# A change to a kernel

A Trainium2 kernel in raw Bass. Each change is traced through the code before it is run; then its result is given, and at the end why.

## The inputs

From the reference program:

~~~python
kernel_name = 'mk_early_fusion_embed_d1_tok_img768_r4_804004'
~~~

The reference program's inputs, by name, type and shape:

~~~text
x: float32 [64, 3, 64, 64]
x_txt: int32 [64, 77]
mask_BS_i1_0: int32 [64, 77]
pos_BS: int32 [64, 77]
mask_BS_i0_1: int32 [64, 77]
itok_BS_0_3: int32 [64, 77]
itok_BS_0_9: int32 [64, 77]
L0_tok_W: float32 [192, 768]
L0_tok_b: float32 [192]
L0_txt_W_word: float32 [30522, 192]
L0_txt_W_type: float32 [2, 192]
L0_txt_W_pos: float32 [128, 192]
L0_txt_W_match_ent: float32 [2, 192]
L0_txt_W_sf_ent: float32 [4, 192]
L0_txt_W_match_tok: float32 [2, 192]
L0_txt_W_sf_tok: float32 [4, 192]
L0_txt_W_etype: float32 [10, 192]
L0_txt_W_atype_ent: float32 [2, 192]
L0_txt_W_amatch: float32 [4, 192]
L0_txt_ln_gamma: float32 [192]
L0_txt_ln_beta: float32 [192]
L0_attn_w_qkv: float32 [192, 768]
L0_attn_temp: float32 [12, 1]
L0_attn_w_out: float32 [768, 192]
L0_attn_b_out: float32 [192]
L0_ffn_P: float32 [8, 192, 16]
L0_ffn_C: float32 [8, 64, 16]
L0_ffn_W1: float32 [8, 64, 16, 32]
L0_ffn_b1: float32 [8, 64, 32]
L0_ffn_W2: float32 [8, 64, 32, 16]
L0_ffn_b2: float32 [8, 64, 16]
L0_ffn_G1: float32 [128, 64]
L0_ffn_g1b: float32 [64]
L0_ffn_G2: float32 [64, 192]
L0_ffn_g2b: float32 [192]
~~~

## The kernel

This version passes the check below. Parts that the changes do not touch are left out, as marked.

~~~python
from contextlib import ExitStack
import numpy as np
import concourse.bass as bass
from concourse import mybir
from concourse.alu_op_type import AluOpType as ALU
ACT = mybir.ActivationFunctionType
AX = mybir.AxisListType
F32 = mybir.dt.float32
BF16 = mybir.dt.bfloat16
I32 = mybir.dt.int32
B = 64
NI, NT = 16, 77
N = NI + NT
TOK = B * N
D = 192
D1 = D - 128
KIN = 768
KC = KIN // 128
JJ = 11
TT = 112
SMALL = 26
HEADS, DH = 12, 64
INNER = HEADS * DH
CH = INNER // 128
UB = 4
UT = UB * N
ST = 124
SUB = UT // ST
UNITS = B // UB
S, R, M, H, G = 8, 16, 64, 32, 64
E = S * M
TN = 496
TILES = TOK // TN
TSUB = TN // ST
EB, KH = M // 16, H // 8
PAIRS = S // 2
BLOCKS = 2 * EB
QUADS = BLOCKS * PAIRS
ZP = [0, 0, 0, 1, 1, 2]
WP = [0, 1, 2, 0, 1, 0]
ZROWS = 6 * R + 3
SENTINEL = -3.0e38
LATE = 28200
ARENA = 38300
CHOSEN = 3.0e38
EPS_TXT, EPS_LN = 1e-12, 1e-5
POOL_QUADS = [q for q in range(QUADS) if q % 8 == 4]
DVE_QUADS = QUADS - len(POOL_QUADS)
AHEAD = 4
OUT1_AT, OUT2_AT = 8, (11, 13)
def wait(eng, sem, value):
    if isinstance(value, int) and value <= 0:
        return
    eng.wait_ge(sem, value)
def dve_gated(tile, quad):
    return DVE_QUADS * tile + sum(q not in POOL_QUADS for q in range(quad + 1))
def pool_quads(tile, quad):
    return len(POOL_QUADS) * tile + sum(q <= quad for q in POOL_QUADS)
def build(nc, t):
    with ExitStack() as ctx:
        def sem(name):
            return ctx.enter_context(nc.semaphore(name))
        def sb(name, shape, dt=F32):
            return ctx.enter_context(nc.sbuf_tensor(name, shape, dt))
        h0 = nc.dram_tensor("h0_scratch", (TOK, D), F32, kind="Internal").ap()
        h1d = nc.dram_tensor("h1_scratch", (TOK, D), F32, kind="Internal").ap()
        zq = nc.dram_tensor("z_parts", (3, S * R, TOK), BF16, kind="Internal").ap()
        bq = nc.dram_tensor("bias_codes", (S * R, TOK), F32, kind="Internal").ap()
        gq = nc.dram_tensor("gate_parts", (3, E, TOK), BF16, kind="Internal").ap()
        ident = sb("ident", [128, 128])
        w1s = sb("w1_stack", [ZROWS, E * H], BF16)
        w2p = sb("w2_pad", [128, S * 16, 32])
        b2p = sb("b2_pad", [128, PAIRS, 3, 32], BF16)
        sel = sb("sel", [128, 128], BF16)
        g1w = sb("g1w", [128, G])
        g1b = sb("g1b", [G, 1])
        g2w = sb("g2w", [G + 1, D])
        arena = sb("arena", [128, ARENA])
        class Carver:
            def __init__(self, start=0, end=ARENA):
                self.at, self.end = start, end
            def __call__(self, rows, shape, dt=F32):
                words = int(np.prod(shape)) * (2 if dt == BF16 else 4)
                words = -(-words // 4)
                ap = arena[0:rows, self.at:self.at + words]
                self.at += words
                assert self.at <= self.end, self.at
                if dt != F32:
                    ap = ap.bitcast(dt)
                if len(shape) > 1:
                    names = "abcd"[:len(shape)]
                    ap = ap.rearrange(f"p ({' '.join(names)}) -> p {' '.join(names)}",
                                      **{n: k for n, k in zip(names, shape)})
                return ap
        banks = [ctx.enter_context(nc.psum_tensor(f"bank{i}", [128, 512], F32)) for i in range(2)]
        pair0 = ctx.enter_context(nc.psum_tensor("pair0", [128, 2, 512], F32))
        pair1 = ctx.enter_context(nc.psum_tensor("pair1", [128, 2, 512], F32))
        banks += [ctx.enter_context(nc.psum_tensor(f"bank{i}", [128, 512], F32)) for i in range(6, 8)]
# ... lines 99 to 201 left out
        hid = c3(128, [4, KH, TN])
        gated = c3(128, [2, PAIRS, KH, TN])
        comb = c3(128, [TN])
        gcopy = c3(128, [TN])
# ... lines 206 to 264 left out
        s_gb, s_gat = sem("gates_spread"), sem("hidden_gated")
# ... lines 266 to 268 left out
        def wait_apart(eng, *waits):
            held = [(sm, v if isinstance(v, int) else eng.to_reg(v)) for sm, v in waits]
            if any(not isinstance(v, int) for _, v in held):
                eng.wait_ge(s_const, 1)
            for sm, v in held:
                wait(eng, sm, v)
        gate_banks, code_bank, out_bank = banks[0:2], banks[3], banks[2]
        def gt_bank(s):
            return (banks[0], banks[1], pair1[:, 1])[s]
        def chunk(s, block, k):
            return (s * EB + block) * KH + k
        h0_b = h0.rearrange("(b n) d -> b n d", b=B)
# ... lines 281 to 291 left out
        s_gc, s_pg = sem("gates_copied"), sem("hidden_gated_by_pool")
        def stage1_over(eng):
            eng.wait_ge(s_todma[0], 64 * 6)
            eng.wait_ge(s_todma[1], 64 * 5)
            eng.wait_ge(s_idma[0], 16 * 4)
            eng.wait_ge(s_idma[1], 16 * 4)
            eng.wait_ge(s_ws, 2)
            eng.wait_ge(s_bc, 3)
            eng.wait_ge(s_w2c, 1)
        def has(u):
            return not isinstance(u, int) or 0 <= u < UNITS
        def stage2_over(eng):
            eng.wait_ge(s_stack, 16 * 9)
            wait(eng, s_h1d, 16 * UNITS)
            wait(eng, s_zd, 48 * UNITS)
            wait(eng, s_gd, 48 * UNITS)
            wait(eng, s_bd, 16 * UNITS)
        block = ctx.enter_context(nc.Block())
        @block.sync
        def _(sp):
            sp.dma_start(widx, t["word_ids"]).then_inc(s_ix, 16)
            sp.dma_start(rowidx, t["row_index"]).then_inc(s_tl, 16)
            sp.dma_start(small_ids, t["small_ids"]).then_inc(s_tl, 16)
            sp.dma_start(pos_ids, t["pos_ids"][0:1, :].to_broadcast([128, B * NT])).then_inc(s_tl, 16)
            sp.dma_start(wpos, t["w_pos"]).then_inc(s_tl, 16)
            sp.dma_start(wsmall, t["w_small"]).then_inc(s_tl, 16)
            sp.dma_start(tgam, t["gamma"][0:1, :].to_broadcast([TT, D])).then_inc(s_tl, 16)
            sp.dma_start(tbet, t["beta"][0:1, :].to_broadcast([TT, D])).then_inc(s_tl, 16)
            sp.dma_start(wtok, t["tok_w"].rearrange("(c p) e -> p c e", p=128)).then_inc(s_xt, 16)
            sp.dma_start(tokb, t["tok_b"]).then_inc(s_xt, 16)
# ... lines 322 to 330 left out
            sp.dma_start(wout, t["w_out"].rearrange("(c p) e -> p c e", p=128)).then_inc(s_w2l, 16)
            sp.dma_start(bout, t["b_out"][0:1, :].to_broadcast([ST, D])).then_inc(s_w2l, 16)
            sp.dma_start(pz0, t["pz"][0:128]).then_inc(s_w2l, 16)
            sp.dma_start(pz1, t["pz"][128:D]).then_inc(s_w2l, 16)
# ... lines 335 to 339 left out
            def store_text(jj, par):
                wait_apart(sp, (s_to, jj + 1))
                for bb in range(4):
                    dst = h0_b[16 * bb:16 * bb + 16, bass.ds(NI + 7 * jj, 7), :]
                    sp.dma_start(dst, tout[:, par, bb]).then_inc(s_todma[par], 16)
# ... lines 345 to 351 left out
            def load_x0(u):
                wait_apart(sp, (s_xn["A"], u))
                sp.dma_start(x0, h0_u[u]).then_inc(s_x0, 16)
            def load_xr(u):
                wait_apart(sp, (s_xb, u))
                sp.dma_start(xr, h0_u[u]).then_inc(s_xr, 16)
            def store_h1(u):
                wait_apart(sp, (s_h1, u + 1))
                sp.dma_start(h1_u[u], h1).then_inc(s_h1d, 16)
            def store_codes(u):
                wait_apart(sp, (s_z3, u + 1))
                for p in range(3):
                    sp.dma_start(zq[p, :, bass.ds(u * UT, UT)], zh[:, p]).then_inc(s_zd, 16)
            def store_gates(u):
                wait_apart(sp, (s_g3, SUB * (u + 1)))
                for p in range(3):
                    sp.dma_start(gq_w[p, :, :, bass.ds(u * UT, UT)], gh[:, p]).then_inc(s_gd, 16)
            def store_bias(u):
                wait_apart(sp, (s_bt, u + 1))
                sp.dma_start(bq[:, bass.ds(u * UT, UT)], bt).then_inc(s_bd, 16)
# ... lines 372 to 396 left out
            stage2_over(sp)
            def load_codes(tile, half):
                for i in range(6):
                    sp.dma_start(zst[R * i:R * i + R, half],
                                 zq_r[ZP[i], half, :, :, bass.ds(tile * TN, TN)]).then_inc(s_zl[half], 16)
            def load_gates(tile, q):
                for p in range(3):
                    for a in range(2):
                        for b in range(2):
                            r = 64 * a + 16 * p
                            sp.dma_start(gst[r:r + 16, 2 * q + b],
                                         gq_r[p, a, q // 2, q % 2, b, :, :, bass.ds(tile * TN, TN)]
                                         ).then_inc(s_gl[q], 16)
            def load_bias(tile):
                wait_apart(sp, (s_cb, tile))
                sp.dma_start(bias_t, bq[:, bass.ds(tile * TN, TN)]).then_inc(s_bl, 16)
            def load_h1(tile):
                wait_apart(sp, (s_out, TSUB // 2 * tile))
                sp.dma_start(h1t, h1_t[tile]).then_inc(s_h1l, 16)
            def store_out(tile, par):
                wait_apart(sp, (s_out, TSUB // 2 * (tile + 1)))
                sp.dma_start(out_t[tile], outt[:, par]).then_inc(s_od[par], 16)
# ... lines 419 to 427 left out
            def refill(tile, q):
                wait_apart(sp, (s_gb, QUADS * (tile - 1) + 8 * (q + 1)),
                           (s_hp1, 2 * QUADS * (tile - 1) + 16 * (q + 1)))
                load_gates(tile, q)
                if q % 2 == 1:
                    load_codes(tile, q // 2)
# ... lines 434 to 452 left out
        def _(pool):
            p_ = nc.gpsimd
            p_.iota(iota_i, pattern=[[0, 1]], base=0, channel_multiplier=1).then_inc(s_const, 1)
            p_.memset(ones_row, 1.0)
            p_.memset(mhalf, -0.5).then_inc(s_const, 1)
            def gather(jj, par):
                wait_apart(pool, (s_emb, jj - 1))
                p_.tensor_copy(wnow[:, par], widx[:, bass.ds(4 * jj, 4)]).then_inc(s_wnow, 1)
                wait_apart(pool, (s_wnow, jj + 1))
                for bb in range(4):
                    p_.indirect_dma_start(
                        word[:, par, bb], None, t["w_word"],
                        bass.IndirectOffsetOnAxis(ap=wnow[:, par, bb:bb + 1], axis=0)).then_inc(s_word[par], 16)
            def text_rstd(jj):
                wait_apart(pool, (s_tmv, jj + 1))
                p_.tensor_scalar_add(tve, tmv[:, :, 1], EPS_TXT).then_inc(s_tve, 1)
                pool.wait_ge(s_tve, jj + 1)
                p_.tensor_tensor(trs, tve, mhalf, ALU.pow).then_inc(s_trs, 1)
            pool.wait_ge(s_ix, 16)
            gather(0, 0)
# ... lines 473 to 505 left out
            p_.memset(lsel, 0.0)
            p_.memset(mh2, -0.5).then_inc(s_c2, 1)
            pool.wait_ge(s_c2, 7)
            def rstd(k, u, eps):
                wait_apart(pool, (s_mv[k], u + 1), (s_xn[k], u))
                p_.tensor_scalar_add(ve[k], mv[k][:, :, 1], eps).then_inc(s_ve[k], 1)
                pool.wait_ge(s_ve[k], u + 1)
                p_.tensor_tensor(rs[k], ve[k], mh2, ALU.pow).then_inc(s_rs[k], 1)
            def z_rest(u):
                pool.wait_ge(s_z1, u + 1)
                p_.tensor_tensor(zr, zf, zh[:, 0], ALU.subtract).then_inc(s_zr, 1)
            def z_part3(u):
                pool.wait_ge(s_z2, u + 1)
                p_.tensor_tensor(zh[:, 2], zr, zh[:, 1], ALU.subtract).then_inc(s_z3, 1)
            def shift(u, s):
                pool.wait_ge(s_v8, SUB * u + s + 1)
                wait(pool, s_se, SUB * u)
                p_.tensor_tensor(sd[:, s].rearrange("p (a b) -> p a b", a=S), sc[:, s, :, 0:M],
                                 v8[:, s, :, 0:1].to_broadcast([ST, S, M]), ALU.subtract).then_inc(s_sd, 1)
            def gates(u, s):
                pool.wait_ge(s_gr, SUB * u + s + 1)
                wait(pool, s_gt, SUB * u)
                p_.tensor_tensor(gg[:, s].rearrange("p (a b) -> p a b", a=S),
                                 gu[:, s].rearrange("p (a b) -> p a b", a=S),
                                 gr[:, s].unsqueeze(2).to_broadcast([ST, S, M]), ALU.mult).then_inc(s_gg, 1)
            def gate_part3(u, s):
                pool.wait_ge(s_g2, SUB * u + s + 1)
                p_.tensor_tensor(gh[:, 2, :, ST * s:ST * s + ST], grr[:, s],
                                 gh[:, 1, :, ST * s:ST * s + ST], ALU.subtract).then_inc(s_g3, 1)
            def w2_pi(u, c):
                pool.wait_ge(s_wpi, CH * u + c + 1)
                p_.tensor_tensor(w2pi[:, c], wpi[:, c], wv[:, c], ALU.mult).then_inc(s_w2pi, 1)
            def attended(u, c):
                if c == 0:
                    pool.wait_ge(s_na, u + 1)
                    pool.wait_ge(s_w2pi, CH * (u + 1))
                o = wpi[:, c].rearrange("p (b n) -> p b n", b=UB)
                p_.tensor_tensor(o, o, natt[:, c].unsqueeze(2).to_broadcast([128, UB, N]), ALU.mult).then_inc(s_o, 1)
            def residual_biased(u):
                pool.wait_ge(s_xr, 16 * (u + 1))
                wait(pool, s_h1, u)
                p_.tensor_tensor(xb, xr, bout.unsqueeze(1).to_broadcast([ST, SUB, D]), ALU.add).then_inc(s_xb, 1)
            def pass_pool(i):
                a, b, g = i, i - 1, i - 2
# ... lines 550 to 578 left out
                if has(a + 1):
                    rstd("A", a + 1, EPS_LN)
                if has(g):
                    gate_part3(g, 0)
                    gate_part3(g, 1)
            pool.wait_ge(s_w2l, 16 * (6 + UB + S))
            rstd("A", 0, EPS_LN)
            for i in range(4):
                pass_pool(i)
            with pool.Fori(4, UNITS - 1) as i:
                pass_pool(i)
            for i in range(UNITS - 1, UNITS + 2):
                pass_pool(i)
            gate_part3(UNITS - 1, 2)
            stage2_over(pool)
            p_.memset(zst[96:ZROWS], 1.0).then_inc(s_ones, 1)
            pool.wait_ge(s_ones, 1)
            p_.memset(y1[G:G + 1], 1.0).then_inc(s_ones, 1)
            def gate_quad(tile, quad):
                block, j = divmod(quad, PAIRS)
                wait(pool, s_code, QUADS * tile + PAIRS * (block - 1))
                pool.wait_ge(s_gc, pool_quads(tile, quad))
                pool.wait_ge(s_hid, 2 * QUADS * tile + 2 * quad + 2)
                for half in range(2):
                    pair = slice(2 * half, 2 * half + 2)
                    p_.tensor_tensor(gated[:, block % 2, j, pair], hid[:, quad % 4, pair],
                                     gcopy.unsqueeze(1).to_broadcast([128, 2, TN]), ALU.mult).then_inc(s_pg, 1)
            def add_bias(tile):
                wait_apart(pool, (s_comb, tile + 1), (s_bl, 16 * (tile + 1)))
                p_.tensor_tensor(code, comb, bias_t, ALU.add).then_inc(s_cb, 1)
            def tile_pool(tile, first):
                for quad in POOL_QUADS:
                    gate_quad(tile, quad)
                    if quad == POOL_QUADS[0] and not first:
                        add_bias(tile - 1)
            tile_pool(0, True)
            with pool.Fori(1, TILES) as tile:
                tile_pool(tile, False)
            add_bias(TILES - 1)
        @block.scalar
        def _(act):
            a_ = nc.scalar
            def image(k):
                act.wait_ge(s_ips, k + 1)
                wait(act, s_idma[k % 2], 16 * (k // 2))
                a_.copy(img[:, k % 2], banks[k % 2][:, 0:D]).then_inc(s_iev, 1)
                act.wait_ge(s_iev, k + 1)
                act.dma_start(h0_b[8 * k:8 * k + 8, 0:NI, :], img[:, k % 2]).then_inc(s_idma[k % 2], 16)
            def mean_off(jj):
                act.wait_ge(s_tneg, jj + 1)
                wait(act, s_tmul, jj - 1)
                for bb in range(4):
                    last = a_.activation(tnorm[:, jj % 2, bb], emb[:, jj % 2, D * bb:D * bb + D], ACT.Identity,
                                         bias=tneg[:, bb:bb + 1])
                last.then_inc(s_xm, 1)
            def b2_part(part, src):
                wait(act, s_br, part)
                for o in range(2):
                    rows = slice(64 * o, 64 * o + 64)
                    last = a_.copy(b2p[rows, :, part, 16 * o:16 * o + 16], src[rows])
                last.then_inc(s_bc, 1)
# ... lines 640 to 669 left out
            def xT(k, u):
                act.wait_ge(s_tp[k], u + 1)
                a_.copy(xt0[k], banks[0][:, 0:UT])
                a_.copy(xt1[k], banks[1][0:D1, 0:UT]).then_inc(s_xt_[k], 1)
            def w_copy(u, c):
                act.wait_ge(s_wp, CH * u + c + 1)
                wait(act, s_w2pi, CH * (u - 1) + c + 1)
                src = pair0[:, c % 2, 0:UT]
                a_.copy(wv[:, c], src).then_inc(s_wv, 1)
                for b in range(UB):
                    last = a_.activation(wsq[:, c, N * b:N * b + N], src[:, N * b:N * b + N], ACT.Square,
                                         accum_out=n2[:, c, b:b + 1])
                last.then_inc(s_wsq, 1)
            def copy_bias(u):
                act.wait_ge(s_bp, u + 1)
                wait(act, s_bd, 16 * u)
                a_.copy(bt, pair1[:, 0, 0:UT]).then_inc(s_bt, 1)
            def z_copies(u):
                act.wait_ge(s_z, u + 1)
                wait(act, s_zd, 48 * u)
                wait(act, s_z3, u)
                a_.copy(zf, pair1[:, 1, 0:UT]).then_inc(s_zf, 1)
                a_.copy(zh[:, 0], pair1[:, 1, 0:UT]).then_inc(s_z1, 1)
            def z_part2(u):
                act.wait_ge(s_zr, u + 1)
                a_.copy(zh[:, 1], zr).then_inc(s_z2, 1)
            def scores_copy(u, s):
                act.wait_ge(s_sp, SUB * u + s + 1)
                wait(act, s_mr, SUB * u)
                wait(act, s_sd, SUB * u)
                a_.copy(sc[:, s, :, 0:M], banks[2][0:ST, :].rearrange("p (a b) -> p a b", a=S)).then_inc(s_sc, 1)
            def logits_exp(u):
                act.wait_ge(s_lm, u + 1)
                a_.activation(pe_, lg, ACT.Exp, bias=nmax, accum_out=psm).then_inc(s_pe, 1)
            def scores_exp(u, s):
                act.wait_ge(s_sd, SUB * u + s + 1)
                wait(act, s_gu, SUB * u)
                a_.activation(se[:, s], sd[:, s], ACT.Exp).then_inc(s_se, 1)
            def gate_part1(u, s):
                act.wait_ge(s_gt, SUB * u + s + 1)
                if s == 0:
                    wait(act, s_gd, 48 * u)
                    wait(act, s_bp, u)
                a_.copy(gh[:, 0, :, ST * s:ST * s + ST],
                        gt_bank(s)[:, 0:4 * ST].rearrange("p (a b) -> p a b", a=4)).then_inc(s_g1, 1)
            def gate_part2(u, s):
                act.wait_ge(s_grr, SUB * u + s + 1)
                a_.copy(gh[:, 1, :, ST * s:ST * s + ST], grr[:, s]).then_inc(s_g2, 1)
# ... lines 718 to 746 left out
                    gate_part2(g, 0)
                    gate_part1(g, 1)
                    gate_part2(g, 1)
                    gate_part1(g, 2)
            for i in range(4):
                if i == 2:
                    act.wait_ge(s_stack, 16 * 9)
                pass_act(i)
            with act.Fori(4, UNITS) as i:
                pass_act(i)
            for i in range(UNITS, UNITS + 2):
                pass_act(i)
            gate_part2(UNITS - 1, 2)
            copy_bias(UNITS - 1)
            stage2_over(act)
            act.wait_ge(s_ones, 2)
            act.wait_ge(s_w, 64)
            def gelu(tile, pair):
                quad = pair // 2
                act.wait_ge(s_hp1, 2 * QUADS * tile + pair + 1)
                before = (tile, quad - 4) if quad >= 4 else (tile - 1, quad - 4 + QUADS)
                if before[1] in POOL_QUADS:
                    wait(act, s_pg, 2 * pool_quads(*before) - 1 + pair % 2)
                elif pair % 2 == 0:
                    wait(act, s_gat, dve_gated(*before))
                a_.activation(hid[:, quad % 4, 2 * (pair % 2):2 * (pair % 2) + 2], (pair0, pair1)[pair % 2][:, :, 0:TN],
                              ACT.Gelu_apprx_tanh).then_inc(s_hid, 1)
            def copy_gates(tile, quad):
                act.wait_ge(s_gb, QUADS * tile + quad + 1)
                wait(act, s_pg, 2 * pool_quads(tile, quad) - 2)
                a_.copy(gcopy, gate_banks[quad % 2][:, 0:TN]).then_inc(s_gc, 1)
            def copy_code(tile):
                act.wait_ge(s_code, QUADS * (tile + 1))
                a_.copy(comb, code_bank[:, 0:TN]).then_inc(s_comb, 1)
            def gelu_out(tile):
                act.wait_ge(s_f1, tile + 1)
                a_.activation(y1[0:G], out_bank[0:G, 0:TN], ACT.Gelu_apprx_tanh,
                              bias=g1b[:]).then_inc(s_y1, 1)
            def tile_act(tile, first):
                for pair in range(2 * QUADS):
                    gelu(tile, pair)
                    if pair % 2 == 1 and pair // 2 in POOL_QUADS:
                        copy_gates(tile, pair // 2)
                    if not first:
                        if pair == 9:
                            copy_code(tile - 1)
                        if pair == 2 * OUT1_AT + 5:
                            gelu_out(tile - 1)
            tile_act(0, True)
            with act.Fori(1, TILES) as tile:
                tile_act(tile, False)
            copy_code(TILES - 1)
            gelu_out(TILES - 1)
        @block.vector
        def _(dve):
            v_ = nc.vector
            v_.memset(ident[:], 0.0)
            v_.memset(sel[:], 0.0)
            v_.memset(tempc, 0.0)
            v_.memset(cbd, 0.0)
            v_.memset(maskh, 1.0)
            v_.memset(headsel, 0.0)
            v_.memset(b2p[:], 0.0)
# ... lines 810 to 815 left out
            def onehots(jj, par):
                wait(dve, s_tps, jj - 1)
                v_.tensor_scalar(ohp[:, par].rearrange("p a b -> p (a b)"), pos_ids[:, bass.ds(jj * 448, 448)],
                                 iota_f, None, ALU.is_equal)
                v_.tensor_scalar(ohs[:, par].rearrange("p a b -> p (a b)"), small_ids[:, bass.ds(jj * 448, 448)],
                                 rowidx, None, ALU.is_equal).then_inc(s_oh, 1)
            def scaled(jj, par):
                dve.wait_ge(s_xm, jj + 1)
                dve.wait_ge(s_trs, jj + 1)
                for bb in range(4):
                    last = v_.scalar_tensor_tensor(out=tmul[:, bb], in0=tnorm[:, par, bb], scalar=trs[:, bb:bb + 1],
                                                   in1=tgam, op0=ALU.mult, op1=ALU.mult)
                last.then_inc(s_tmul, 1)
            def shifted(jj, par):
                dve.wait_ge(s_tmul, jj + 1)
                wait(dve, s_todma[par], use_count(jj, par))
                v_.tensor_tensor(tout[:, par], tmul, tbet.unsqueeze(1).to_broadcast([TT, 4, D]),
                                 ALU.add).then_inc(s_to, 1)
            def use_count(jj, par):
                if isinstance(jj, int):
                    return 64 * (jj // 2)
                return 32 * (jj - par)
            def text_step(jj, par):
# ... lines 839 to 861 left out
                dve.wait_ge(s_tmv, jj + 1)
                v_.tensor_scalar(tneg, tmv[:, :, 0], -1.0, None, ALU.mult).then_inc(s_tneg, 1)
            onehots(0, 0)
            for jj in range(3):
# ... lines 866 to 869 left out
            def b2_rest(part, src):
                dve.wait_ge(s_bc, part + 1)
                for o in range(2):
                    rows = slice(64 * o, 64 * o + 64)
                    last = v_.tensor_tensor(b2r[rows], src[rows], b2p[rows, :, part, 16 * o:16 * o + 16],
                                            ALU.subtract)
                last.then_inc(s_br, 1)
# ... lines 877 to 895 left out
            def bn_stats(k, u, src):
                for s in range(SUB):
                    last = v_.bn_stats(st[k][:, s], src[:, s])
                last.then_inc(s_st[k], 1)
            def bn_aggr(k, u):
                wait_apart(dve, (s_st[k], u + 1))
                for s in range(SUB):
                    last = v_.bn_aggr(mv[k][:, s], st[k][:, s])
                last.then_inc(s_mv[k], 1)
            def norm(k, u, src, s):
                if s == 0:
                    dve.wait_ge(s_rs[k], u + 1)
                    wait(dve, s_tp[k], u)
                one = v_.tensor_scalar(xn[k][:, s], src[:, s], mv[k][:, s, 0:1], rs[k][:, s:s + 1],
                                       ALU.subtract, ALU.mult)
                if s == SUB - 1:
                    one.then_inc(s_xn[k], 1)
            def top8(u, s):
                n = SUB * u + s
                wait_apart(dve, (s_sc, n + 1), (s_sd, SUB * u))
                for g in range(S):
                    last = v_.max(v8[:, s, g], sc[:, s, g, 0:M])
                last.then_inc(s_v8, 1)
            def top4(u, s):
                dve.wait_ge(s_v8, SUB * u + s + 1)
                v_.tensor_copy(v4[:, s, :, 0:4], v8[:, s, :, 0:4]).then_inc(s_v4, 1)
            def mark(u, s):
                wait_apart(dve, (s_v4, SUB * u + s + 1))
                for g in range(S):
                    last = v_.match_replace(mr[:, s, g], v4[:, s, g], sc[:, s, g], CHOSEN)
                last.then_inc(s_mr, 1)
            def raw(u, s):
                n = SUB * u + s
                dve.wait_ge(s_se, n + 1)
                dve.wait_ge(s_mr, n + 1)
                wait(dve, s_gg, SUB * u)
                v_.scalar_tensor_tensor(out=gu[:, s].rearrange("p (a b) -> p a b", a=S), in0=mr[:, s, :, 0:M],
                                        scalar=CHOSEN, in1=se[:, s].rearrange("p (a b) -> p a b", a=S),
                                        op0=ALU.is_equal, op1=ALU.mult).then_inc(s_gu, 1)
            def raw_sum(u, s):
                dve.wait_ge(s_gu, SUB * u + s + 1)
                v_.tensor_reduce(gs[:, s], gu[:, s].rearrange("p (a b) -> p a b", a=S), AX.X, ALU.add).then_inc(s_gs, 1)
            def raw_recip(u, s):
                dve.wait_ge(s_gs, SUB * u + s + 1)
                v_.reciprocal(gr[:, s], gs[:, s]).then_inc(s_gr, 1)
            def rest(u, s):
                n = SUB * u + s
                dve.wait_ge(s_g1, n + 1)
                wait(dve, s_g3, SUB * u)
                v_.tensor_tensor(grr[:, s], gt_bank(s)[:, 0:4 * ST].rearrange("p (a b) -> p a b", a=4),
                                 gh[:, 0, :, ST * s:ST * s + ST], ALU.subtract).then_inc(s_grr, 1)
            def pi_recip(u):
                dve.wait_ge(s_pe, u + 1)
                v_.reciprocal(prc, psm).then_inc(s_pr, 1)
            def pi_made(u):
                dve.wait_ge(s_pr, u + 1)
                v_.tensor_scalar(pi[:, 0:N], pe_, prc, None, ALU.mult).then_inc(s_pi, 1)
            def pi_sum(u):
                dve.wait_ge(s_pi, u + 1)
                v_.tensor_reduce(pss, pi[:, 0:N], AX.X, ALU.add).then_inc(s_ps, 1)
            def pi_sum_eps(u):
                dve.wait_ge(s_ps, u + 1)
                v_.tensor_scalar(pse, pss, 1e-8, None, ALU.add).then_inc(s_pse, 1)
            def pi_complete(u):
                dve.wait_ge(s_pse, u + 1)
                v_.reciprocal(pi[:, N:N + 1], pse).then_inc(s_pix, 1)
            def w_pi(u, c):
                dve.wait_ge(s_pb, CH * u + c + 1)
                pb = pair0[:, c % 2, 0:UB * (N + 1)].rearrange("p (b n) -> p b n", b=UB)
                v_.tensor_tensor(wpi[:, c].rearrange("p (b n) -> p b n", b=UB),
                                 wv[:, c].rearrange("p (b n) -> p b n", b=UB), pb[:, :, 0:N],
                                 ALU.mult).then_inc(s_wpi, 1)
                v_.tensor_copy(rsc[:, c], pb[:, :, N]).then_inc(s_rsc, 1)
            def attn_dots(u, c):
                dve.wait_ge(s_w2pi, CH * u + c + 1)
                v_.tensor_reduce(dots[:, c], w2pi[:, c].rearrange("p (b n) -> p b n", b=UB), AX.X,
                                 ALU.add).then_inc(s_dt, 1)
            def neg_attn(u):
                dve.wait_ge(s_dt, CH * (u + 1))
                dve.wait_ge(s_rsc, CH * (u + 1))
                v_.tensor_tensor(dsc, dots, rsc, ALU.mult).then_inc(s_ds, 1)
                dve.wait_ge(s_ds, u + 1)
                v_.tensor_scalar(dmi, dsc, -1.0, -1.0, ALU.mult, ALU.add).then_inc(s_dm, 1)
                dve.wait_ge(s_dm, u + 1)
                v_.reciprocal(natt, dmi).then_inc(s_na, 1)
            def norms_floored(u):
                dve.wait_ge(s_wsq, CH * (u + 1))
                v_.tensor_scalar(n2m, n2, 1e-24, None, ALU.max).then_inc(s_nm, 1)
            def norms_inverted(u):
                dve.wait_ge(s_nm, u + 1)
                v_.reciprocal(inv, n2m).then_inc(s_inv, 1)
            def head_weights(u):
                dve.wait_ge(s_inv, u + 1)
                for b in range(UB):
                    last = v_.tensor_tensor(lsel[:, b, :, 0:HEADS], maskh,
                                            inv[:, :, b:b + 1].to_broadcast([128, CH, HEADS]), ALU.mult)
                last.then_inc(s_L, 1)
            def logits_max(u):
                dve.wait_ge(s_lg, u + 1)
                v_.tensor_scalar(lg, pair1[:, 0, 0:N], tempc, None, ALU.mult).then_inc(s_lt, 1)
                dve.wait_ge(s_lt, u + 1)
                v_.tensor_reduce(nmax, lg, AX.X, ALU.max, negate=True).then_inc(s_lm, 1)
            def residual(u, half):
                if half == 0:
                    dve.wait_ge(s_hp, u + 1)
                    dve.wait_ge(s_xb, u + 1)
                    wait(dve, s_h1d, 16 * u)
                    v_.tensor_tensor(h1[:, 0:2], banks[3][0:ST, 0:2 * D].rearrange("p (a b) -> p a b", a=2),
                                     xb[:, 0:2], ALU.add)
                else:
                    v_.tensor_tensor(h1[:, 2], banks[2][0:ST, 0:D], xb[:, 2], ALU.add).then_inc(s_h1, 1)
# ... lines 1007 to 1081 left out
                    residual(b, 1)
                if has(b):
                    dve.wait_ge(s_h1, b + 1)
                    bn_stats("G", b, h1)
            dve.wait_ge(s_x0, 16)
            bn_stats("A", 0, x0)
            bn_aggr("A", 0)
            for s in range(SUB):
                norm("A", 0, x0, s)
            for i in range(4):
                pass_dve(i)
            with dve.Fori(4, UNITS - 1) as i:
                pass_dve(i)
            for i in range(UNITS - 1, UNITS + 2):
                pass_dve(i)
            rest(UNITS - 1, 2)
            stage2_over(dve)
            def gate_quad(tile, quad):
                dve.wait_ge(s_hid, 2 * QUADS * tile + 2 * quad + 2)
                dve.wait_ge(s_gb, QUADS * tile + quad + 1)
                block, j = divmod(quad, PAIRS)
                if j == 0 or quad - 1 in POOL_QUADS:
                    wait(dve, s_code, QUADS * tile + PAIRS * (block - 1))
                v_.tensor_tensor(gated[:, block % 2, j], hid[:, quad % 4],
                                 gate_banks[quad % 2][:, 0:TN].unsqueeze(1).to_broadcast([128, KH, TN]),
                                 ALU.mult).then_inc(s_gat, 1)
            def add_out(tile, half, par):
                dve.wait_ge(s_f2, 2 * tile + half + 1)
                if half == 0:
                    dve.wait_ge(s_h1l, 16 * (tile + 1))
                    if isinstance(tile, int):
                        dve.wait_ge(s_od[par], 16 * (tile // 2 + 1))
                    else:
                        wait(dve, s_od[par], 8 * (tile - par) + 16)
                v_.tensor_tensor(outt[:, par, 2 * half:2 * half + 2],
                                 out_bank[0:ST, 0:2 * D].rearrange("p (a b) -> p a b", a=2),
                                 h1t[:, 2 * half:2 * half + 2], ALU.add).then_inc(s_out, 1)
            def tile_dve(tile, par, first):
                for quad in range(QUADS):
                    if quad not in POOL_QUADS:
                        gate_quad(tile, quad)
                    if not first:
                        for half in range(2):
                            if quad == OUT2_AT[half] + 1:
                                add_out(tile - 1, half, 1 - par)
            tile_dve(0, 0, True)
            with dve.Fori(0, (TILES - 2) // 2) as i:
                for k in range(2):
                    tile_dve(2 * i + 1 + k, 1 - k, False)
            tile_dve(TILES - 1, 1, False)
            add_out(TILES - 1, 0, 1)
            add_out(TILES - 1, 1, 1)
        @block.tensor
        def _(pe):
            t_ = nc.tensor
            def image(k):
                wait(pe, s_iev, k - 1)
                for c in range(KC):
                    t_.matmul(banks[k % 2][:, 0:D], xt[:, c, 128 * k:128 * k + 128], wtok[:, c],
                              start=(c == 0), stop=False)
                t_.matmul(banks[k % 2][:, 0:D], ones_row, tokb, start=False, stop=True).then_inc(s_ips, 1)
            def tables(jj, par):
                pe.wait_ge(s_oh, jj + 1)
                wait(pe, s_emb, jj - 1)
                for bb in range(4):
                    o = (pair0, pair1)[par][0:TT, bb // 2, D * (bb % 2):D * (bb % 2) + D]
                    t_.matmul(o, ohp[:, par, bb], wpos, start=True, stop=False)
                    last = t_.matmul(o, ohs[:, par, bb], wsmall, start=False, stop=True)
                last.then_inc(s_tps, 1)
# ... lines 1151 to 1167 left out
            def transposes(k, u, other_done):
                pe.wait_ge(s_xn[k], u + 1)
                wait(pe, *other_done)
                for s in range(SUB):
                    t_.transpose(banks[0][:, ST * s:ST * s + ST], xn[k][:, s, 0:128], ident[0:ST, 0:ST])
                    last = t_.transpose(banks[1][0:D1, ST * s:ST * s + ST], xn[k][:, s, 128:D],
                                        ident[0:ST, 0:ST])
                last.then_inc(s_tp[k], 1)
            def w_product(u, c):
                if c == 0:
                    pe.wait_ge(s_xt_["A"], u + 1)
                if c < 2:
                    wait(pe, s_rsc, CH * (u - 1) + 5 + c)
                else:
                    wait(pe, s_wsq, CH * u + c - 1)
                o = pair0[:, c % 2, 0:UT]
                t_.matmul(o, wq0[:, 128 * c:128 * c + 128], xt0["A"], start=True, stop=False)
                t_.matmul(o, wq1[:, 128 * c:128 * c + 128], xt1["A"], start=False, stop=True).then_inc(s_wp, 1)
            def bias(u):
                pe.wait_ge(s_g3, SUB * (u + 1))
                wait(pe, s_lt, u + 3 if has(u + 2) else UNITS)
                for i in range(6):
                    for j in range(PAIRS):
                        mm = t_.matmul(pair1[32 * j:32 * j + 32, 0, 0:UT], b2p[:, j, WP[i]], gh[:, ZP[i], j],
                                       start=(i == 0), stop=(i == 5), skip_group_check=True)
                mm.then_inc(s_bp, 1)
            def z_product(u):
                pe.wait_ge(s_xt_["G"], u + 1)
                wait(pe, s_grr, SUB * u)
                t_.matmul(pair1[:, 1, 0:UT], pz0, xt0["G"], start=True, stop=False)
                t_.matmul(pair1[:, 1, 0:UT], pz1, xt1["G"], start=False, stop=True).then_inc(s_z, 1)
            def scores(u, s):
                if s == 0:
                    pe.wait_ge(s_zf, u + 1)
                    pe.wait_ge(s_h1, u + 1)
                wait(pe, s_sc, SUB * u + s)
                t_.matmul(banks[2][0:ST, :], zf[:, ST * s:ST * s + ST], cbd, start=True, stop=True).then_inc(s_sp, 1)
            def logits(u):
                pe.wait_ge(s_L, u + 1)
                wait(pe, s_bt, u - 2)
                for b in range(UB):
                    for c in range(CH):
                        last = t_.matmul(pair1[32 * b:32 * b + 32, 0, 0:N], lsel[:, b, c],
                                         wsq[:, c, N * b:N * b + N], start=(c == 0), stop=(c == CH - 1))
                last.then_inc(s_lg, 1)
            def spread_pi(u, c):
                pe.wait_ge(s_pix, u + 1)
                if c < 2:
                    pe.wait_ge(s_wsq, CH * u + 5 + c)
                else:
                    wait(pe, s_rsc, CH * u + c - 1)
                for b in range(UB):
                    last = t_.matmul(pair0[:, c % 2, (N + 1) * b:(N + 1) * (b + 1)], headsel[:, b, c],
                                     pi, start=True, stop=True)
                last.then_inc(s_pb, 1)
            def gates_transposed(u, s):
                pe.wait_ge(s_z1, u + 1)
                pe.wait_ge(s_gg, SUB * u + s + 1)
                for q in range(4):
                    last = t_.transpose(gt_bank(s)[:, ST * q:ST * q + ST], gg[:, s, 128 * q:128 * q + 128],
                                        ident[0:ST, 0:ST])
                last.then_inc(s_gt, 1)
            def out_product(u, s):
                if s == 0:
                    pe.wait_ge(s_o, CH * (u + 1))
                    wait(pe, s_h1, u)
                if s == 2:
                    wait(pe, s_sc, SUB * u)
                o = banks[3][0:ST, D * s:D * s + D] if s < 2 else banks[2][0:ST, 0:D]
                for c in range(CH):
                    last = t_.matmul(o, wpi[:, c, ST * s:ST * s + ST], wout[:, c], start=(c == 0), stop=(c == CH - 1))
                if s == 2:
                    last.then_inc(s_hp, 1)
            def pass_pe(i):
# ... lines 1242 to 1258 left out
                for c in range(CH):
                    if has(a):
                        w_product(a, c)
                    if has(g) and c < SUB:
                        scores(g, c)
                if has(g - 1):
# ... lines 1265 to 1283 left out
            for i in range(UNITS, UNITS + 2):
                pass_pe(i)
            bias(UNITS - 1)
            stage2_over(pe)
            pe.wait_ge(s_ones, 2)
            pe.wait_ge(s_w, 64)
            def hidden(tile, pair):
                block, j = divmod(pair // 2, PAIRS)
                o, eb = divmod(block, EB)
                if pair % QUADS == 0:
                    pe.wait_ge(s_zl[o], 96 * (tile + 1))
                wait(pe, s_hid, 2 * QUADS * tile + pair - 1)
                for a in range(2):
                    x = chunk(2 * j + o, eb, 2 * (pair % 2) + a) * 128
                    mm = t_.matmul((pair0, pair1)[pair % 2][:, a, 0:TN], w1s[:, x:x + 128], zst[:, o, j],
                                   start=True, stop=True)
                mm.then_inc(s_hp1, 1)
            def spread(tile, quad):
                block, j = divmod(quad, PAIRS)
                if quad % (QUADS // 4) == 0:
                    pe.wait_ge(s_gl[block // 2], 192 * (tile + 1))
                before = (tile, quad - 2) if quad >= 2 else (tile - 1, quad - 2 + QUADS)
                if before[1] in POOL_QUADS:
                    pe.wait_ge(s_gc, pool_quads(*before))
                else:
                    wait(pe, s_gat, dve_gated(*before))
                rows = slice(64 * (j % 2), 64 * (j % 2) + 48)
                t_.matmul(gate_banks[quad % 2][:, 0:TN], sel[rows], gst[rows, block, j // 2],
                          start=True, stop=True).then_inc(s_gb, 1)
            def decode(tile, block, k):
                if k == 0:
                    pe.wait_ge(s_gat, dve_gated(tile, PAIRS * block + PAIRS - 1))
                    wait(pe, s_pg, 2 * pool_quads(tile, PAIRS * block + PAIRS - 1))
                    if block == 0:
                        wait(pe, s_comb, tile)
                o, eb = divmod(block, EB)
                for j in range(PAIRS):
                    mm = t_.matmul(code_bank[32 * j:32 * j + 32, 0:TN], w2p[:, chunk(2 * j + o, eb, k)],
                                   gated[:, block % 2, j, k], start=(block == 0 and k == 0),
                                   stop=(block == BLOCKS - 1 and k == KH - 1), skip_group_check=True)
                mm.then_inc(s_code, 1)
            def out1(tile):
                pe.wait_ge(s_cb, tile + 1)
                pe.wait_ge(s_h1l, 16 * (tile + 1))
                t_.matmul(out_bank[0:G, 0:TN], g1w[:], code, start=True, stop=True).then_inc(s_f1, 1)
            def out2(tile, half):
                pe.wait_ge(s_y1, tile + 1)
                if half == 1:
                    pe.wait_ge(s_out, 2 * tile + 1)
                for k in range(2):
                    x = ST * (2 * half + k)
                    mm = t_.matmul(out_bank[0:ST, D * k:D * k + D], y1[:, x:x + ST], g2w[:],
                                   start=True, stop=True)
                mm.then_inc(s_f2, 1)
            def tile_pe(tile, first, last):
                def spread_next(quad):
                    if quad + 1 < QUADS:
                        spread(tile, quad + 1)
                    elif not last:
                        spread(tile + 1, 0)
                def hidden_ahead(quad, ahead):
                    pair = 2 * quad + ahead
                    if pair < 2 * QUADS:
                        hidden(tile, pair)
                    elif not last:
                        hidden(tile + 1, pair - 2 * QUADS)
                def decode_next(quad):
                    block, k = divmod(quad - PAIRS, KH)
                    if block >= 0:
                        decode(tile, block, k)
                    elif not first:
                        decode(tile - 1, BLOCKS - 1, k)
                for quad in range(QUADS):
                    spread_next(quad)
                    hidden_ahead(quad, AHEAD)
                    decode_next(quad)
                    hidden_ahead(quad, AHEAD + 1)
                    if not first:
                        if quad == OUT1_AT:
                            out1(tile - 1)
                        for half in range(2):
                            if quad == OUT2_AT[half]:
                                out2(tile - 1, half)
# ... lines 1367 to 1378 left out
def kernel(**inputs):
# ... lines 1380 to 1382 left out
    def ids(x):
        return x.reshape(4, 16, 11, 7).transpose(2, 0, 1, 3)
# ... lines 1385 to 1420 left out
    for name, v in arrays.items():
        v = np.ascontiguousarray(v)
        feed["in_" + name] = v
        t[name] = nc.dram_tensor("in_" + name, v.shape, mybir.dt.from_np(v.dtype), kind="ExternalInput").ap()
    t["out"] = nc.dram_tensor("out_h", (B, N, D), F32, kind="ExternalOutput").ap()
# ... lines 1426 to 1429 left out
~~~

## The check

Each version is built for the chip and then run in the instruction-level simulator with its race detector on. The run must end, and the outputs must be finite and agree with the reference within bounds. A version can fail by a data race, a semaphore race, a deadlock, NaN or inf, wrong values, a read of memory that it has not written, or a refusal by the build. The simulator fills memory that was never written with NaN and refuses most reads of bytes that still belong to an earlier tile. The race detector takes semaphore waits and drains, with what follows from them, as order. Queue order serves between TensorE's matmuls and transposes, except in the row-tile case below; on another engine it does not order a compute instruction's write after an earlier compute instruction's read, whatever the distance. It also counts as data races, when nothing orders them, two engines on one PSUM bank and 32-partition quadrant, reads included; two matmuls from different row tiles of one tiling mode into one bank and quadrant; and two Pool instructions in which different Q7 cores both read or both write the same 16 partitions, the cores being counted from each operand's start partition. A wait on an engine's compute instruction covers its earlier compute instructions. Most reads of SBUF or PSUM bytes last written under another tensor's name are refused, padding included.

## Change 1, to the kernel above

~~~diff
--- before.py
+++ after.py
@@ -44,18 +44,15 @@
 ARENA = 38300
 CHOSEN = 3.0e38
 EPS_TXT, EPS_LN = 1e-12, 1e-5
-POOL_QUADS = [q for q in range(QUADS) if q % 8 == 4]
-DVE_QUADS = QUADS - len(POOL_QUADS)
+SHARED = [q for q in range(QUADS) if q % 4 == 3]
 AHEAD = 4
 OUT1_AT, OUT2_AT = 8, (11, 13)
 def wait(eng, sem, value):
     if isinstance(value, int) and value <= 0:
         return
     eng.wait_ge(sem, value)
-def dve_gated(tile, quad):
-    return DVE_QUADS * tile + sum(q not in POOL_QUADS for q in range(quad + 1))
-def pool_quads(tile, quad):
-    return len(POOL_QUADS) * tile + sum(q <= quad for q in POOL_QUADS)
+def shared(tile, quad):
+    return len(SHARED) * tile + sum(q <= quad for q in SHARED)
 def build(nc, t):
     with ExitStack() as ctx:
         def sem(name):
@@ -597,19 +594,17 @@
             def gate_quad(tile, quad):
                 block, j = divmod(quad, PAIRS)
                 wait(pool, s_code, QUADS * tile + PAIRS * (block - 1))
-                pool.wait_ge(s_gc, pool_quads(tile, quad))
+                pool.wait_ge(s_gc, shared(tile, quad))
                 pool.wait_ge(s_hid, 2 * QUADS * tile + 2 * quad + 2)
-                for half in range(2):
-                    pair = slice(2 * half, 2 * half + 2)
-                    p_.tensor_tensor(gated[:, block % 2, j, pair], hid[:, quad % 4, pair],
-                                     gcopy.unsqueeze(1).to_broadcast([128, 2, TN]), ALU.mult).then_inc(s_pg, 1)
+                p_.tensor_tensor(gated[:, block % 2, j, 2:4], hid[:, quad % 4, 2:4],
+                                 gcopy.unsqueeze(1).to_broadcast([128, 2, TN]), ALU.mult).then_inc(s_pg, 1)
             def add_bias(tile):
                 wait_apart(pool, (s_comb, tile + 1), (s_bl, 16 * (tile + 1)))
                 p_.tensor_tensor(code, comb, bias_t, ALU.add).then_inc(s_cb, 1)
             def tile_pool(tile, first):
-                for quad in POOL_QUADS:
+                for quad in SHARED:
                     gate_quad(tile, quad)
-                    if quad == POOL_QUADS[0] and not first:
+                    if quad == SHARED[1] and not first:
                         add_bias(tile - 1)
             tile_pool(0, True)
             with pool.Fori(1, TILES) as tile:
@@ -765,15 +760,15 @@
                 quad = pair // 2
                 act.wait_ge(s_hp1, 2 * QUADS * tile + pair + 1)
                 before = (tile, quad - 4) if quad >= 4 else (tile - 1, quad - 4 + QUADS)
-                if before[1] in POOL_QUADS:
-                    wait(act, s_pg, 2 * pool_quads(*before) - 1 + pair % 2)
+                if pair % 2 == 1 and before[1] in SHARED:
+                    wait(act, s_pg, shared(*before))
                 elif pair % 2 == 0:
-                    wait(act, s_gat, dve_gated(*before))
+                    wait(act, s_gat, QUADS * before[0] + before[1] + 1)
                 a_.activation(hid[:, quad % 4, 2 * (pair % 2):2 * (pair % 2) + 2], (pair0, pair1)[pair % 2][:, :, 0:TN],
                               ACT.Gelu_apprx_tanh).then_inc(s_hid, 1)
             def copy_gates(tile, quad):
                 act.wait_ge(s_gb, QUADS * tile + quad + 1)
-                wait(act, s_pg, 2 * pool_quads(tile, quad) - 2)
+                wait(act, s_pg, shared(tile, quad) - 1)
                 a_.copy(gcopy, gate_banks[quad % 2][:, 0:TN]).then_inc(s_gc, 1)
             def copy_code(tile):
                 act.wait_ge(s_code, QUADS * (tile + 1))
@@ -785,7 +780,7 @@
             def tile_act(tile, first):
                 for pair in range(2 * QUADS):
                     gelu(tile, pair)
-                    if pair % 2 == 1 and pair // 2 in POOL_QUADS:
+                    if pair % 2 == 1 and pair // 2 in SHARED:
                         copy_gates(tile, pair // 2)
                     if not first:
                         if pair == 9:
@@ -1100,10 +1095,11 @@
                 dve.wait_ge(s_hid, 2 * QUADS * tile + 2 * quad + 2)
                 dve.wait_ge(s_gb, QUADS * tile + quad + 1)
                 block, j = divmod(quad, PAIRS)
-                if j == 0 or quad - 1 in POOL_QUADS:
+                if j == 0:
                     wait(dve, s_code, QUADS * tile + PAIRS * (block - 1))
-                v_.tensor_tensor(gated[:, block % 2, j], hid[:, quad % 4],
-                                 gate_banks[quad % 2][:, 0:TN].unsqueeze(1).to_broadcast([128, KH, TN]),
+                n = KH // 2 if quad in SHARED else KH
+                v_.tensor_tensor(gated[:, block % 2, j, 0:n], hid[:, quad % 4, 0:n],
+                                 gate_banks[quad % 2][:, 0:TN].unsqueeze(1).to_broadcast([128, n, TN]),
                                  ALU.mult).then_inc(s_gat, 1)
             def add_out(tile, half, par):
                 dve.wait_ge(s_f2, 2 * tile + half + 1)
@@ -1118,8 +1114,7 @@
                                  h1t[:, 2 * half:2 * half + 2], ALU.add).then_inc(s_out, 1)
             def tile_dve(tile, par, first):
                 for quad in range(QUADS):
-                    if quad not in POOL_QUADS:
-                        gate_quad(tile, quad)
+                    gate_quad(tile, quad)
                     if not first:
                         for half in range(2):
                             if quad == OUT2_AT[half] + 1:
@@ -1302,20 +1297,20 @@
                 block, j = divmod(quad, PAIRS)
                 if quad % (QUADS // 4) == 0:
                     pe.wait_ge(s_gl[block // 2], 192 * (tile + 1))
+                wait(pe, s_gat, QUADS * tile + quad - 1)
                 before = (tile, quad - 2) if quad >= 2 else (tile - 1, quad - 2 + QUADS)
-                if before[1] in POOL_QUADS:
-                    pe.wait_ge(s_gc, pool_quads(*before))
-                else:
-                    wait(pe, s_gat, dve_gated(*before))
+                if before[1] in SHARED:
+                    wait(pe, s_gc, shared(*before))
                 rows = slice(64 * (j % 2), 64 * (j % 2) + 48)
                 t_.matmul(gate_banks[quad % 2][:, 0:TN], sel[rows], gst[rows, block, j // 2],
                           start=True, stop=True).then_inc(s_gb, 1)
             def decode(tile, block, k):
                 if k == 0:
-                    pe.wait_ge(s_gat, dve_gated(tile, PAIRS * block + PAIRS - 1))
-                    wait(pe, s_pg, 2 * pool_quads(tile, PAIRS * block + PAIRS - 1))
+                    pe.wait_ge(s_gat, QUADS * tile + PAIRS * (block + 1))
                     if block == 0:
                         wait(pe, s_comb, tile)
+                if k == KH // 2:
+                    pe.wait_ge(s_pg, shared(tile, PAIRS * (block + 1) - 1))
                 o, eb = divmod(block, EB)
                 for j in range(PAIRS):
                     mm = t_.matmul(code_bank[32 * j:32 * j + 32, 0:TN], w2p[:, chunk(2 * j + o, eb, k)],
~~~

### Trace

**Step 1. Inventory of the diff.**
- Constants: `POOL_QUADS` (q%8==4) becomes `SHARED` (q%4==3); `dve_gated` and `pool_quads` become `shared`.
- Pool `gate_quad`: one multiply on `[2:4]` of `hid`/`gated`, one `s_pg` increment instead of two; `add_bias` moves to `SHARED[1]`.
- - ACT `gelu`: changed waits on `s_pg`/`s_gat` before reusing a `hid` slot. `copy_gates`: `s_pg` threshold `shared-1`, now run for SHARED quads.
- DVE `gate_quad`: runs for all quads, with n=2 of 4 chunks on SHARED ones; the `s_code` wait is kept only at j==0. `tile_dve` calls it unconditionally.
- PE `spread`: always waits `s_gat`, and also `s_gc` after a SHARED quad. `decode`: `s_gat` at k==0, `s_pg` at k==2.

**Step 2. Constants.** M=64 and H=32 give EB=4 and KH=4. S=8 gives PAIRS=4, so BLOCKS=8 and QUADS=32. SHARED = 3,7,…,31, eight quads, each the j==3 quad of its block. `shared(0,3)`=1, `shared(0,31)`=8, `shared(-1,31)`=0.

**Step 3. Do the halves of `gated` cover every chunk?** DVE writes 0:2 and Pool writes 2:4 of quads 3,7,…. Other quads get 0:4 from DVE. All four k are written. The Pool operands are SBUF tiles (`gated`, `hid`, `gcopy`), so the Trainium skill's rule that GpSimd cannot touch PSUM is kept.

**Step 4. `decode`.** For tile 0, block 0, k=0 waits `s_gat`≥4, so DVE has done quads 0..3. At k=2 it waits `s_pg`≥1, so Pool has done quad 3. Chunks 0 and 1 come from DVE only. Middle: block 4 waits gat≥20 and pg≥5. Last: block 7 waits 32 and 8. With one increment per DVE quad and one per Pool quad, the counts match.

**Step 5. Reuse of `gated[block%2]`.** DVE at j==0 waits `s_code` ≥ 32*tile+4*(block-1), which is the end of block-2. For block 2 that is 4, meaning block 0 decoded. Later j on DVE follow the same wait, and j==0 now always runs on DVE. Pool waits for the same value in its own `gate_quad`. Closed.

**Step 6. Reuse of `hid`.** ACT pair 14 (quad 7) overwrites `hid[3,0:2]`, read by DVE quad 3: before=(0,3), wait gat≥4. Pair 15 overwrites `hid[3,2:4]`, read by Pool: wait pg≥1. For a non-shared quad, pair 8 waits gat≥1, which covers DVE quad 0, and pair 9 follows that wait. At tile 1, pair 6 has before=(0,31): gat≥32; pair 7 waits pg≥8. Closed.

**Step 7. Reuse of `gcopy`.** `copy_gates(0,7)` waits pg≥1, so Pool has read the quad 3 value. Pool quad 7 waits `s_gc`≥2. Closed.

**Step 8. Reuse of the gate banks by PE.** `spread(0,5)` overwrites banks[1], which holds quad 3: it waits gat≥4 and gc≥1. Both readers are done. `spread(1,0)` waits gat≥31 (quad 30), and `spread(1,1)` waits gat≥32 and gc≥8. For tile 0, quad 1 the gc value is 0 and the wait is skipped, with no earlier stage-3 reader. PE against the readers is ordered.

**Step 9. The two readers against each other.** Does anything order the DVE and ACT reads of one gate bank? For quad 3 in tile 0 the accesses are:
- ACT: `a_.copy(gcopy, gate_banks[quad % 2][:, 0:TN])` reads banks[1], all 128 partitions. Its waits are `s_gb`≥4 and `s_pg`≥0, the latter skipped; it is queued behind gelu pair 7.
- DVE: `v_.tensor_tensor(gated[:, block % 2, j, 0:n], …, gate_banks[quad % 2][:, 0:TN]…)` reads banks[1], all 128 partitions. Its waits are `s_hid`≥8 and `s_gb`≥4; j=3, so there is no `s_code` wait.

`s_hid`≥8 comes from gelu pair 7, which precedes the ACT copy in the queue, so it says nothing about the copy being finished. DVE never waits `s_gc`, and the ACT copy has no `s_gat` wait for this quad. ACT's latest gat wait so far, at pair 6, is for before=(-1,31), value 0, and is skipped. So neither read is ordered before the other.

In fact both become ready together: pair 7 completes, DVE starts on quad 3 if free, and ACT goes on to the copy. The Trainium skill's PSUM page states that two different engines on one bank and 32-partition quadrant raise `PSUM_COLLISION`, ScalarE read with VectorE read included, with no arbitration. The check counts it too, reads included.

**Step 10. Could a later chain close it?** For quad 7, ACT's latest gat wait is pair 14's gat≥4 (DVE quad 3), and `s_pg`≥1 says only that Pool finished quad 3. DVE quad 7 waits hid≥16 and gb≥8. The gb increment of `spread(0,7)` carries gat≥6 and nothing about the quad 7 reads. The same gap recurs at every SHARED quad, 8 times per tile. The kernel before had no such pair, since `if quad not in POOL_QUADS` left DVE no read of the gates of a quad that ACT copied.

**Step 11. Can a neighbouring DVE quad also meet the copy?** DVE quad 2 reads banks[0], a different bank. Quad 5 on banks[1] follows `spread(0,5)`, which waits gc≥1. Only the same quad collides.

**Step 12. Deadlock.** `decode(0,0,2)` is issued at quad 6 and waits pg≥1. Pool quad 3 needs gc≥1 and hid≥8; ACT needs hidden pair 7, issued at quad 1 (ahead 5), and `spread(0,3)`, issued at quad 2. Both come earlier. `out1(tile-1)` at quad 8 waits `s_cb`, which Pool issues after `gate_quad(tile,7)`. That needs ACT pair 15 (hidden issued at quad 5) and `spread(7)` at quad 6. `copy_code` comes at pair 9, its decodes having been issued at quads 0..3 of this tile. PE's block 0 decode at quad 4 waits `s_comb`≥tile, which needs only pairs up to 9 and those decodes. No cycle shows.

**Step 13. `code` and `comb` reuse.** `add_bias(t)` waits `s_comb`≥t+1, which follows `s_code`≥32(t+1), issued by PE after `out1(t-1)`, the earlier reader of `code`. `copy_code(t)` follows the same chain past `s_cb`. Closed.

**Step 14. Weighing.** Slot counts, coverage and liveness hold. The fault is the unordered ACT and DVE reads of banks[1] for each SHARED quad, first at quad 3 of tile 0. No wait orders them on any schedule, and it is met ahead of any output comparison. The forecast is a PSUM bank conflict, reported as a data race.

Verdict before the run: it fails with a data race (chance of passing: 3 in 100).

### Result

The version failed with a data race.

~~~text
PsumBankConflict: PSUM bank conflict (core 0): DVE READ(bank1) and the earlier Activation READ(bank1) both use PSUM bank 1, partitions 0-31, and nothing orders them: the earlier instruction is Activation instruction #899 and engine DVE is only synchronized with Activation instructions through #898.
Prior Instruction I-2569 : ACT TensorCopy wait:S[gates_spread]>=4 out=[dt.float32@arena_set+30256:[[38300, 128], [1, 496]]] in=[dt.float32@bank1_set:[[512, 128], [1, 496]]]  update:S[gates_copied]++1
Current Instruction I-4632 : DVE TensorTensor wait:S[gates_spread]>=4 out=[dt.float32@arena_set+19840:[[38300, 128], [1, 992]]] in=[dt.float32@arena_set+11904:[[38300, 128], [1, 992]], dt.float32@bank1_set:[[512, 128], [0, 2], [1, 496]]] op=AluOpType.mult  update:S[hidden_gated]++1
~~~

## Trying a fix

Step 9 found this: Activation #899 (I-2569) is the `gcopy` copy of quad 3, and DVE I-4632, with `[1, 992]` output, its `n` = 2 multiply. Both wait `gates_spread`>=4; DVE's knowledge stops at #898. A DVE wait on `s_gc` must order every SHARED pair.

~~~diff
--- before.py
+++ after.py
@@ -1098,4 +1098,6 @@
                 if j == 0:
                     wait(dve, s_code, QUADS * tile + PAIRS * (block - 1))
+                if quad in SHARED:
+                    dve.wait_ge(s_gc, shared(tile, quad))
                 n = KH // 2 if quad in SHARED else KH
                 v_.tensor_tensor(gated[:, block % 2, j, 0:n], hid[:, quad % 4, 0:n],
~~~

`shared(tile, quad)` counts exactly the copies through this quad, so DVE reads banks[1] only after ACT's copy; `spread` already separates later uses. The copy needs the current spread, pair 7 and its like, and Pool's previous shared quad, none of which needs this DVE multiply, so no cycle follows. `add_bias` sits after Pool quad 7 and needs only earlier decodes and a bias load. A fault in left-out lines remains the main risk. Chance of passing: 90 in 100.

The patched version passed the check.

The pass confirms the missing order: the patched version finished with no race or deadlock reported. It was not run on a chip. The patch cures the fault and keeps the split; it gives up overlap of the two reads on SHARED quads.

The forecast's "needs only earlier decodes and a bias load" is false: `add_bias` also waits `s_comb`, raised by ACT's `copy_code` after pair 9.

## Why change 1 failed

The deciding rule is that two engines on one PSUM bank and 32-partition quadrant conflict, reads included. It stands in the check and on the Trainium skill's PSUM page.

In the earlier kernel, `if quad not in POOL_QUADS` left DVE no read of the gates of a quad that ACT copied; DVE read the same bank only for other quads.

A chip would be harmed too if the reads overlap. The page measured ScalarE-read with VectorE-read raising `PSUM_COLLISION` and mostly returning wrong data. This kernel on a chip: not run.

The trace in hindsight. The forecast was right, and step 9 decided it. Step 10 extends the gap to all eight SHARED quads per tile; the code supports this, while the failing run shows only the first.

That failure confirms that reads against reads count, but stopped before testing the rest. The patched version then ran to the end and passed, which agrees with the coverage and counts of steps 3 and 4, the reuse arguments of steps 5 to 8 and 13, and the liveness argument of step 12, there with one more wait on DVE. One sentence of step 12 says too much: the `s_comb` wait does not need only pairs up to 9 and the decodes, since `copy_gates(tile, 3)` also stands before `copy_code` in ACT's queue. It needs `spread(tile, 3)`, which PE issues at quad 2, so the conclusion stands.

To carry over. When a change lets two engines access one PSUM bank and 32-partition quadrant, at the same or at other columns, check that semaphore waits or a drain, directly or through a chain, put one access after the other, because the PSUM page and this check count read against read too.
